# A change to a kernel

A Trainium2 kernel in raw Bass. Each change is traced through the code before it is run; then its result is given, and at the end why.

## The inputs

The reference program's inputs, by name, type and shape:

~~~text
L0_attn_x: float32 [2, 1024, 512]
L0_attn_Wq: float32 [512, 512]
L0_attn_bq: float32 [512]
L0_attn_Wk: float32 [512, 16]
L0_attn_bk: float32 [16]
L0_attn_Wv: float32 [512, 16]
L0_attn_bv: float32 [16]
L0_attn_Wo: float32 [512, 512]
L0_attn_bo: float32 [512]
L0_ffn_w_gate_up: float32 [2752, 512]
L0_ffn_w_down: float32 [512, 1376]
L1_attn_Wq: float32 [512, 512]
L1_attn_Wk: float32 [512, 128]
L1_attn_Wv: float32 [512, 128]
L1_attn_Wo: float32 [512, 512]
L1_ffn_W_base: float32 [512, 512]
L1_ffn_b_base: float32 [512]
L1_ffn_W_router: float32 [8, 512]
L1_ffn_lora_A: float32 [8, 16, 512]
L1_ffn_lora_B: float32 [8, 512, 16]
~~~

## The kernel

This version passes the check below. Parts that the changes do not touch are left out, as marked.

~~~python
from contextlib import ExitStack
import concourse.bass as bass
from concourse import mybir
ALU = mybir.AluOpType
ACT = mybir.ActivationFunctionType
BF16 = mybir.dt.bfloat16
F32 = mybir.dt.float32
F32R = mybir.dt.float32r
U32 = mybir.dt.uint32
AX_X = mybir.AxisListType.X
P = 128
B, N, D = 2, 1024, 512
T = B * N
TT = T // P
KC = D // P
CH = 512
NCH = T // CH
H, DH = 32, 16
HG = 4
NG = H // HG
KT = N // P
QC = N // CH
TPC = CH // P
F = 1376
FT = -(-F // P)
E, R = 8, 16
W_SLOTS = 3
ROUNDS = [list(range(j, min(j + W_SLOTS, FT))) for j in range(0, FT, W_SLOTS)]
# ... lines 29 to 31 left out
SLOTS = 3
GROUPS = B * NG
SP_RING, PQ = 3, 2
# ... lines 35 to 37 left out
HI_LAG = 2
PARTS = [2, 3]
ROWS = [3 * DH, 6 * DH]
# ... lines 41 to 44 left out
XN_RING = [4, TT]
NX = TPC * HG
MAX_END = [1.0, 0.95]
LAST_MAX_END = [0.42, 0.0]
AHEAD = [6, NX]
FIRST_PROJ = [7, 2]
# ... lines 51 to 56 stand in the diff
    kts = TPC * (qc + 1) if causal else KT
    return [(kt, h, max(0, kt - TPC * qc) * P if causal else 0) for kt in range(kts) for h in range(HG)]
def weight_views(t, j):
    w = width_f(j)
    gu = KC * 2 * P
    return (t[:, 0:gu].rearrange("p (q c) -> p q c", c=P)[:, :, 0:w], t[0:w, gu:gu + D])
def row0(h):
    return HALF * (h // 2)
NORMS = [(None, c, None, k) for c in range(QC) for k in (0, 2)]
def max_blocks():
    heads = (2, 0, 3, 1)
    blocks = []
    for n in range(B * NG):
        r = [[(n, c, qt, h) for qt in range(TPC) for h in heads] for c in range(QC)]
        before = [(n - 1, 1, None, None)] if n else []
        first = r[0]
        if n == GROUPS - 2:
            first = first[:2]
            for i, norm in enumerate(NORMS):
                first = first + r[0][2 + 3 * i:5 + 3 * i] + [norm]
            first = first + r[0][2 + 3 * len(NORMS):]
# ... lines 78 to 83 stand in the diff
    items = [item for block in max_blocks() for item in block]
    return items.index(NORMS[-1]) + 1
def tail_ring():
# ... lines 87 to 89 left out
def build(nc, x, wq0, bq0, wk0, bk0, wv0, bv0, wo0, bo0, wgu, wdn, wq1, wk1, wv1, wo1,
          wbase, bbase, wrt, la, lb, rcos, rsin, out):
    ctx = ExitStack()
    with ctx:
        def sb(name, shape, dt=F32):
            return ctx.enter_context(nc.sbuf_tensor(name, shape, dt))
        def sem(name):
            return ctx.enter_context(nc.semaphore(name))
        qparts = [nc.dram_tensor(f"qparts{l}", [B * H, PARTS[l] * DH, N], (F32, BF16)[l], kind="Internal").ap() for l in (0, 1)]
        kparts = [nc.dram_tensor(f"kparts{l}", [B * kv, PARTS[l] * DH, N], (F32, BF16)[l], kind="Internal").ap()
                  for l, kv in ((0, 1), (1, NG))]
        acc = sb("acc", [P, TT, D])
        xnT = sb("xnT", [P, KC, T])
        w_q = sb("w_q", [P, KC, D])
        w_kv = sb("w_kv", [P, KC, 256])
        w_o = sb("w_o", [P, KC, D])
        bias_q = sb("bias_q", [P, KC])
        bias_kv = sb("bias_kv", [2 * DH, 1])
        bias_o = sb("bias_o", [P, D])
        v_all = sb("v_all", [P, GROUPS, KT, DH + 1])
        ident = sb("ident", [P, P])
# ... lines 111 to 121 left out
        with ExitStack() as own:
            def fb(name, shape, dt=F32):
                return own.enter_context(nc.sbuf_tensor(name, shape, dt))
            GU = KC * 2 * P
# ... lines 126 to 135 left out
        NQ = KC + 1
        SLOT = HG * N // 2 + N
        PROJECTION = NQ * (2 + PARTS[0]) * CH + 2 * N
# ... lines 139 to 150 left out
        AR = 26 * 1024
# ... lines 152 to 156 left out
        used = [0]
        def region(cols, dt=F32, parts=P):
            a = used[0]
            used[0] += cols
            assert used[0] <= AR, used[0]
            v = arena[0:parts, a:a + cols]
            return v if dt == F32 else v.bitcast(dt)
# ... lines 164 to 176 stand in the diff
        gap = region(TT)
        egap = region(TT)
        esum = region(TT)
        winv = region(TT)
        wt1 = region(TT)
        wt2 = region(TT)
# ... lines 183 to 188 stand in the diff
        part0, part1 = [], []
        for m in range(NQ):
            both = region(PARTS[0] * CH)
            part0.append(both.bitcast(F32R).rearrange("p (s q) -> p s q", s=PARTS[0]))
            part1.append(both[:, 0:PARTS[1] * CH // 2].bitcast(BF16).rearrange("p (s q) -> p s q", s=PARTS[1]))
        rope_cos = region(N)
        rope_sin = region(N)
        assert used[0] == PROJECTION
        used[0] = 0
# ... lines 198 to 201 left out
        used[0] = PROJECTION + SLOTS * SLOT
# ... lines 203 to 218 left out
        def bank(i, n=1):
            return ps[:, i * CH:(i + n) * CH]
        def sems(l):
# ... lines 222 to 226 left out
            names += ((
                     "gu_ready silu_done prod_done hhi_done hid_done whi_done w_ready xhi_done xc_ready slot_free y_ready "
                     "y_evac ").split(), (
                     "hl_ready hl_sb gap_done egap_done hw_done hwT_ready hwT_sb b_ready b_evac ").split())[l]
            S = {n: sem(f"{n}_{l}") for n in names}
            S["q_out"] = [sem(f"q_out{m}_{l}") for m in range(NQ)]
            S["slot_in"] = [sem(f"slot_in{u}_{l}") for u in range(SLOTS)]
            S["m_in"] = [sem(f"m_in{c}_{l}") for c in range(QC)]
            S["o_out"] = [sem(f"o_out{c}_{l}") for c in range(QC)]
            S["raw_in"] = [sem(f"raw_in{i}_{l}") for i in range(2 - 2 * l)]
# ... lines 237 to 242 stand in the diff
        x_in = [sem(f"x_in{g}") for g in range(NCH)]
        rope_in = sem("rope_in")
        bias_in = [sem("bias_in0"), sem("bias_in1")]
        swap = [i ^ 1 for i in range(32)]
        const_a = sem("const_a")
        const_b = sem("const_b")
        iota_done = sem("iota_done")
        sel_made = sem("sel_made")
        dve_chain = sem("dve_chain")
        KVW = [DH, NG * DH]
        V_STEPS = [NCH, TT]
# ... lines 254 to 257 left out
        def _(sp):
# ... lines 259 to 263 left out
            def load_projections(l):
                S = L[l]
                wq, wk, wv = ((wq0, wk0, wv0), (wq1, wk1, wv1))[l]
                kw = KVW[l]
                r = "(k p) n -> p k n"
                sp.dma_start(w_q[:, :, :], wq.rearrange(r, p=P)).then_inc(S["wp_in"], 16)
                sp.dma_start(w_kv[:, :, 0:kw], wk.rearrange(r, p=P)).then_inc(S["wp_in"], 16)
                sp.dma_start(w_kv[:, :, kw:2 * kw], wv.rearrange(r, p=P)).then_inc(S["wp_in"], 16)
                if l == 0:
                    load_output_weight(0)
                    sp.dma_start(bias_q[:, :], bq0).then_inc(S["wp_in"], 16)
                    sp.dma_start(bias_kv[0:DH, :], bk0.rearrange("(p a) -> p a", a=1)).then_inc(S["wp_in"], 16)
                    sp.dma_start(bias_kv[DH:2 * DH, :], bv0.rearrange("(p a) -> p a", a=1)).then_inc(S["wp_in"], 16)
                    sp.dma_start(bias_o[:, :], bo0.partition_broadcast(P)).then_inc(bias_in[0], 16)
            def load_ffn0(js):
                S = L[0]
                for j in js:
# ... lines 281 to 285 left out
                    for g in range(2):
                        sp.dma_start(gu[:, :, g, 0:w], wgu[:, g * F + j * P:g * F + j * P + w].rearrange("(k p) n -> p k n", p=P)).then_inc(S["raw_in"][j % 2], 16)
                    sp.dma_start(raw[0:w, GU:GU + D], wdn[j * P:j * P + w, :]).then_inc(S["raw_in"][j % 2], 16)
# ... lines 289 to 297 stand in the diff
                with sp.Fori(0, QC) as cc:
                    for m in range(NQ):
                        sp.wait_ge(S["lo_done"], (b * QC + cc) * NQ + m + 1)
                        for s in range(PARTS[l]):
                            p = part1[m][:, s, :] if l else part0[m][:, s, :].bitcast(F32)
                            rows = slice(s * DH, (s + 1) * DH)
                            if m < KC:
                                h0 = b * H + m * (P // DH)
                                dst, src = qparts[l][h0:h0 + P // DH, rows, bass.ts(cc, CH)], p
                            elif l == 0:
                                dst, src = kparts[l][b:b + 1, rows, bass.ts(cc, CH)], p[0:DH, :]
                            else:
                                dst, src = kparts[l][b * NG:(b + 1) * NG, rows, bass.ts(cc, CH)], p
                            sp.dma_start(dst, src).then_inc(S["q_out"][m], 16)
# ... lines 312 to 338 left out
            def max_rows(l, u, c, m):
                S = L[l]
                sp.wait_ge(S["m_ready"], m + 1)
                if l:
                    for s in range(MROWS):
                        r = ROWS[1] + s
                        sp.dma_start(q_slot1[u][r:r + 1, c, :, :].rearrange("o h (t q) -> o (h t) q", q=P),
                                     negm1[c][0:NX, s, :]).then_inc(S["m_in"][c], 16)
                    return
                for t in range(2):
                    for s in range(MROWS):
                        r = HALF * t + ROWS[0] + s
                        sp.dma_start(q_slot[u][r:r + 1, c, :, :].rearrange("o h (t q) -> o (h t) q", q=P),
                                     negm0[c][t * NX // 2:(t + 1) * NX // 2, s, :].bitcast(F32)).then_inc(S["m_in"][c], 16)
            def store_o(l, n, c):
                S = L[l]
                sp.wait_ge(S["o_copied"], n * QC + c + 2)
                b = n // NG
                for h in range(HG):
                    head = n % NG * HG + h
                    r = head % (P // DH) * DH
                    sp.dma_start(xnT[r:r + DH, head // (P // DH), b * N + c * CH:b * N + (c + 1) * CH],
                                 o_sb[c][32 * h:32 * h + DH, :]).then_inc(S["o_out"][c], 16)
                    sp.dma_start(inv[head * TPC:(head + 1) * TPC, b * QC + c, :],
                                 o_sb[c][32 * h + DH:32 * h + DH + 1, :].rearrange("o (a q) -> o a q", q=P)).then_inc(S["o_out"][c], 16)
            def attention(l):
                S = L[l]
# ... lines 366 to 379 stand in the diff
                    if n + SLOTS - 1 < GROUPS:
                        sp.wait_ge(S["pv_done"], n * group_quads[l] + PQ)
                        load_slot(l, n + SLOTS - 1)
                    store_o(l, n, 0)
                    if n < GROUPS - 1:
                        max_rows(l, v, 0, (n + 1) * QC)
                    store_o(l, n, 1)
                    if l == 0 and n == 2:
                        sp.wait_ge(S["q_ready"], NCH * NQ)
# ... lines 389 to 398 left out
            load_ffn0(range(W_SLOTS, W_SLOTS + 2))
            load_projections(0)
            load_ffn0(range(W_SLOTS + 2, FT))
# ... lines 402 to 410 stand in the diff
            S = L[1]
            for t in range(TT):
                sp.wait_ge(S["y2_evac"], t + 1)
# ... lines 414 to 417 left out
        def _(pool):
            pool.memset(ident[:, :], 0.0).then_inc(const_a, 1)
# ... lines 420 to 434 left out
            pool.iota(iota8u[:, :], pattern=[[1, E]], base=0, channel_multiplier=0).then_inc(iota_done, 1)
            pool.wait_ge(iota_done, 1)
            pool.tensor_copy(iota8[:, :], iota8u[:, :]).then_inc(iota_done, 1)
            for l in (0, 1):
                S = L[l]
# ... lines 440 to 451 stand in the diff
                    stage_v(n)
                def low(c):
                    pool.wait_ge(S["xo_hi_done"], KC * (c + 1))
                    pool.tensor_tensor(xo_lo[:, c % 2, :, :], xnT[:, :, c * CH:(c + 1) * CH], xo_hi[:, c % 2, :, :].bitcast(F32),
                                       ALU.subtract).then_inc(S["xo_ready"], 1)
                at = 0
                for n in range(GROUPS):
                    for c in range(QC):
                        if c == 1 and 1 <= n <= TT // 2:
                            if n == 1:
                                pool.wait_ge(bias_in[l], 16)
                                pool.wait_ge(S["b_evac"] if l else S["y_evac"], TT if l else TT * len(ROUNDS) + 1)
                            for t in (2 * n - 2, 2 * n - 1):
                                pool.tensor_tensor(acc[:, t, :], acc[:, t, :], bias_o[:, :], ALU.add).then_inc(S["acc_biased"], 1)
# ... lines 466 to 487 left out
        def _(act):
            for l in (0, 1):
# ... lines 490 to 493 left out
                def copy_T(g):
                    for t in range(g * TPC, (g + 1) * TPC):
                        act.wait_ge(S["xn_T"], t + 1)
                        src = bank(T_BANKS[t % 4] if l else 4 + t % 4)
# ... lines 498 to 513 left out
                if l == 0:
# ... lines 515 to 538 left out
                    for r, js in enumerate(ROUNDS):
                        for c in range(NCH):
# ... lines 541 to 548 left out
                            if after:
                                w_high(ROUNDS[r + 1][0])
                            if len(js) > 2:
                                gate(r, c, 2)
                            if after:
                                for j in ROUNDS[r + 1][1:]:
                                    w_high(j)
# ... lines 556 to 564 stand in the diff
                    c, m = divmod(i, NQ)
                    rows = DH if (m == KC and l == 0) else P
                    if c:
                        act.wait_ge(S["q_out"][m], c * (16 * PARTS[l]))
                    dst = part1[m][0:rows, 0, :] if l else part0[m][0:rows, 0, :]
                    act.activation(dst, src[0:rows, :], ACT.Identity, bias=bias).then_inc(S["hi_done"], 1)
                def high_roped(i):
                    act.wait_ge(S["rope_done"], i + 1)
                    high(i, q32[i % NQ], 0.0)
                def middle(i):
# ... lines 575 to 610 stand in the diff
                def xo_high(c, k):
                    if c < QC:
                        act.wait_ge(S["x_done"], norms_through())
                    else:
                        act.wait_ge(S["on_ready"], (c - QC) * KC + k + 1)
                        act.wait_ge(S["y2_ready"], (c - 1) * TPC)
                    act.activation(xo_hi[:, c % 2, k, :], xnT[:, k, c * CH:(c + 1) * CH], ACT.Copy).then_inc(S["xo_hi_done"], 1)
                def attend():
                    local = 0
                    halves = 0
                    def copy_o(n, c, through):
                        act.wait_ge(S["pv_done"], through + PQ)
                        act.wait_ge(S["o_out"][c], (n + 1) * O_BYTES)
                        act.activation(o_sb[c], bank(7), ACT.Copy).then_inc(S["o_copied"], 1)
# ... lines 625 to 653 left out
        def _(dve):
# ... lines 655 to 691 left out
            for l in (0, 1):
                S = L[l]
                if l == 0:
# ... lines 695 to 699 left out
                    def w_low(j):
                        n = j % W_SLOTS
                        dve.wait_ge(S["whi_done"], 2 * (j + 1))
                        last = None
                        for raw, hi, lo in zip(weight_views(w_raw[:, j % 2, :], j), weight_views(w_hi[:, n, :], j),
                                               weight_views(w_lo[:, n, :], j)):
                            last = dve.tensor_tensor(lo, raw, hi.bitcast(F32), ALU.subtract)
# ... lines 707 to 746 left out
                                dve.tensor_tensor(acc[:, t, :], acc[:, t, :], bank(4 + t % TPC), ALU.add).then_inc(S["y_evac"], 1)
# ... lines 748 to 752 left out
                else:
# ... lines 754 to 786 left out
                    dve.tensor_tensor(gate, gate1, gate2, ALU.add).then_inc(dve_chain, 1)
                    made[0] += 1
                    dve.wait_ge(dve_chain, made[0])
                    for t in range(TT):
# ... lines 791 to 804 stand in the diff
                    c, m = divmod(i, NQ)
                    pos = slice(c % QC * CH, (c % QC + 1) * CH)
                    dve.wait_ge(S["q32_ready"], i + 1)
                    chained(dve.stream_shuffle(rest[m], q32[m], swap))
                    wait_chain()
                    chained(dve.tensor_tensor(q32[m], q32[m], rope_cos[:, pos], ALU.mult))
                    chained(dve.tensor_tensor(rest[m], rest[m], rope_sin[:, pos], ALU.mult))
                    wait_chain()
                    dve.tensor_tensor(q32[m], q32[m], rest[m], ALU.add).then_inc(S["rope_done"], 1)
                def lower(i):
                    m = i % NQ
                    rows = DH if m == KC else P
                    dve.wait_ge(S["hi_done"], i + 1)
                    dve.wait_ge(S["q32_ready"], i + 1)
                    dve.tensor_tensor(part0[m][0:rows, 1, :], q32[m][0:rows, :], part0[m][0:rows, 0, :].bitcast(F32),
                                      ALU.subtract).then_inc(S["lo_done"], 1)
                def remainder(i):
                    m = i % NQ
                    dve.wait_ge(S["hi_done"], i + 1)
                    dve.tensor_tensor(rest[m], q32[m], part1[m][:, 0, :], ALU.subtract).then_inc(S["rest_ready"], 1)
                def lowest(i):
# ... lines 826 to 849 stand in the diff
                    if n is None:
                        o = xnT[:, h:h + 2, c * CH:(c + 1) * CH]
                        dve.tensor_tensor(o, o, src.rearrange("p (k q) -> p k q", k=2), ALU.mult).then_inc(S["x_done"], 1)
                        return
                    if qt is not None:
                        dve.tensor_reduce(maxes[c][:, h * TPC + qt:h * TPC + qt + 1], src[:, 0:max_width(l == 1, c, qt)],
                                          AX_X, ALU.max).then_inc(S["x_done"], 1)
                        return
                    if n:
                        dve.wait_ge(S["m_in"][c], n * (16 * M_DMAS[l]))
                    low_in = negm1[c][0:NX, 0, :] if l else negm0[c][0:NX, 0, :].bitcast(F32)
                    negm = negm1 if l else negm0
                    mt = src[0:NX, 0:P]
                    dve.tensor_scalar(negm[c][0:NX, 0, :], mt, -1.0, None, ALU.mult).then_inc(S["mhi_done"], 1)
                    dve.wait_ge(S["mhi_done"], n * QC + c + 1)
                    dve.scalar_tensor_tensor(negm[c][0:NX, 1, :], mt, -1.0, low_in, ALU.mult,
# ... lines 866 to 880 stand in the diff
                def norm(c):
                    for k in range(KC):
                        r = ring.index(("norm", c, k))
                        dve.wait_ge(S["norm_ready"], c - QC + 1)
                        o = xnT[:, k, c * CH:(c + 1) * CH]
                        dve.tensor_tensor(o, o, bank(3 + r % 4), ALU.mult).then_inc(S["on_ready"], 1)
# ... lines 887 to 890 left out
                def evac(t0, t1):
                    for t in range(t0, t1):
                        src = bank(3 + ring.index(("tile", t // TPC, t)) % 4)
                        dve.wait_ge(S["acc_biased"], t + 1)
                        dve.wait_ge(S["y2_ready"], t + 1)
                        if l == 0:
                            dve.tensor_tensor(acc[:, t, :], acc[:, t, :], src, ALU.add).then_inc(S["y2_evac"], 1)
# ... lines 898 to 931 left out
        def _(pe):
# ... lines 933 to 937 left out
            for l in (0, 1):
                S = L[l]
                def transpose_x(t):
# ... lines 941 to 944 left out
                    for k in range(KC):
                        last = pe.transpose(dst[:, k * P:(k + 1) * P], xn[l][t % XN_RING[l]][:, k * P:(k + 1) * P], ident[:, :])
                    last.then_inc(S["xn_T"], 1)
                if l == 0:
                    for t in range(TPC):
                        transpose_x(t)
                    pe.sem_inc(S["hid_done"], 1)
                    pe.sem_inc(S["y_evac"], 1)
                    def chunk_of_round(r, js, c):
                        p = c % 2
                        base = NCH * W_SLOTS * r + c * len(js)
                        def down(n):
# ... lines 957 to 961 left out
                            for t in range(TPC):
                                q = slice(t * P, (t + 1) * P)
                                last = passes(bank(4 + t), h_hi[0:w, n % 2, q], h_lo[0:w, n % 2, q], w_hi[0:w, n, GU:GU + D],
# ... lines 965 to 970 left out
                        for n, j in enumerate(js):
# ... lines 972 to 974 left out
                            for g in range(2):
                                for k in range(KC):
                                    f0 = (2 * k + g) * P
                                    last = passes(bank(2 * g + n % 2)[0:w, :], w_hi[:, n, f0:f0 + w], w_lo[:, n, f0:f0 + w],
                                                  x_hi[:, p, k, :], x_lo[:, p, k, :], k == 0, k == KC - 1)
                            last.then_inc(S["gu_ready"], 1)
                            if n == 0 and r == 0 and c < NCH - 1:
                                pe.wait_ge(S["y_evac"], c * TPC + 1)
# ... lines 983 to 990 left out
                else:
                    def lora_in(g):
                        for t in range(g * TPC, (g + 1) * TPC):
                            pe.wait_ge(S["xnT_ready"], t + 1)
                            if t < 4:
                                pe.wait_ge(L[0]["y2_evac"], TT)
                            else:
                                pe.wait_ge(S["hl_sb"], t - 3)
                            for k in range(KC):
                                last = pe.matmul(bank(3 + t % 4)[:, 0:E * R + E], xnT[:, k, t * P:(t + 1) * P], w_ar[:, k, :],
                                                 start=(k == 0), stop=(k == KC - 1))
# ... lines 1002 to 1008 stand in the diff
                    for g in range(1, NCH):
# ... lines 1010 to 1078 stand in the diff
                            rows = slice(32 * k, 32 * (k + 1))
                            mm = pe.matmul(dst[:, a * P:(a + 1) * P], sel[rows, a, :], inv[rows, c, :], start=True, stop=True,
                                           tile_position=(32 * k, 0))
# ... lines 1082 to 1090 left out
                def tail_step(step):
# ... lines 1092 to 1109 left out
                    last = passes(dst, xo_hi[:, c % 2, k, q], xo_lo[:, c % 2, k, q], wo_hi[:, k, :], wo_lo[:, k, :], k == 0, k == KC - 1)
# ... lines 1111 to 1114 left out
                blocks = max_blocks()
                items_in_all = sum(len(b) for b in blocks)
                starts = [sum(len(b) for b in blocks[:n]) for n in range(GROUPS)]
                def max_piece(j, n, c, qt, h, k0, k1, w):
                    dst = bank(3 + 2 * (j % 2), 2)
                    if n is None:
                        pe.wait_ge(S["inv_ready"], 1)
                        pe.wait_ge(S["x_done"], j - 1)
                        broadcast([dst[:, 0:CH], dst[:, CH:2 * CH]], c, h).then_inc(S["x_ready"], 1)
                        return
                    if k0 == 0 and j >= 2:
                        pe.wait_ge(S["x_done"], j if (n, c, qt) == (GROUPS - 1, 1, None) else j - 1)
                    if qt is None:
                        pe.transpose(dst[0:NX, 0:P], maxes[c], ident[:, :]).then_inc(S["x_ready"], 1)
                        return
                    u = n % SLOTS
                    if causal:
                        last = pe.matmul(dst[:, k0:k1], q_slot1[u][0:ROWS[1], c, h, qt * P:(qt + 1) * P], k_slot1[u][0:ROWS[1], k0:k1],
                                         start=True, stop=k1 < w)
                        if k1 == w:
                            last = pe.matmul(dst[:, w - P:w], identb[:, :], mask_qk[:, :], start=False, stop=True)
                    else:
                        r = row0(h)
                        last = pe.matmul(dst[:, k0:k1], q_slot[u][r:r + ROWS[0], c, h % 2, qt * P:(qt + 1) * P].bitcast(F32R),
                                         k_slot[u][r:r + ROWS[0], k0:k1].bitcast(F32R), start=True, stop=True, tile_position=(r, 0))
                    if k1 == w:
                        last.then_inc(S["x_ready"], 1)
                def pieces(n, lo, hi):
                    r = []
                    for e, item in enumerate(blocks[n]):
                        if lo <= e < hi:
                            w = 1 if item[2] is None else max_width(causal, item[1], item[2])
                            r += [(starts[n] + e,) + item + (k0, min(w, k0 + CH), w) for k0 in range(0, w, CH)]
                    return r
                def cut(n):
                    return blocks[n].index((n, 0, None, None)) + AHEAD[l] - 1
                def pace(todo):
                    cost = [900 if item[1] is None else 0 if item[3] is None else w + 100 for *item, k0, k1, w in todo]
                    at, before = [], 0
                    for (*item, k0, k1, w), c in zip(todo, cost):
                        at.append(before + (0 if causal else c * k0 // w))
                        before += c if k1 == w else 0
                    return [OFFSET[l] + a * MAX_END[l] * group_items / max(1, before) for a in at]
                def first_piece(piece):
# ... lines 1159 to 1164 stand in the diff
                    masked = 0
                    def pv_quad():
                        quad = [pending.pop(0) for _ in range(HG)]
# ... lines 1168 to 1170 left out
                        for idx, _, n, c, kt, h, q0, nkt in quad:
                            if kt == 0 and h == 0:
                                pe.wait_ge(S["o_copied"], n * QC + c + 1)
                            mm = pe.matmul(bank(7)[32 * h:32 * h + DH + 1, q0:CH], v_slot[n % SLOTS][:, kt, :], prob[idx % P_RING][:, q0:CH],
                                           start=(kt == 0), stop=(kt == nkt - 1), tile_position=(0, 32 * h))
                        mm.then_inc(S["pv_done"], 1)
                    for n in range(GROUPS):
                        u = n % SLOTS
                        has_next = n < GROUPS - 1
                        pe.wait_ge(S["v_slot_ready"], n + 1 + SLOTS)
# ... lines 1181 to 1187 left out
                        done = 0
# ... lines 1189 to 1217 left out
                                        if tail_at < before_end:
                                            tail_step(tail_at)
                                            tail_at += 1
# ... lines 1221 to 1230 stand in the diff
def kernel(**inputs):
    import numpy as _np
    import concourse.bacc as _bacc
# ... lines 1234 to 1263 left out
~~~

## The check

Each version is built for the chip and then run in the instruction-level simulator with its race detector on. The run must end, and the outputs must be finite and agree with the reference within bounds. A version can fail by a data race, a semaphore race, a deadlock, NaN or inf, wrong values, a read of memory that it has not written, or a refusal by the build. The simulator fills memory that was never written with NaN and refuses most reads of bytes that still belong to an earlier tile.

## Change 1, to the kernel above

~~~diff
--- before.py
+++ after.py
@@ -51,6 +51,11 @@
 STEPS_PER_QUAD = 3
 O_BYTES = 128
 T_BANKS = (0, 1, 2, 7)
+HWT_RING = 8
+ROPE_AT = {0: 0, 1: 1, 2: 2, 3: 3, 4: 4, 5: 5, 7: 6, 9: 7, 12: 8, 15: 9}
+PRODUCT_AT = {1: 5, 4: 6, 7: 7, 10: 8, 13: 9}
+FIRST_MAX_AT = [12, 14]
+MAX_PER_PRODUCT = [3, 6]
 def width_f(j):
     return min(P, F - j * P)
 def main_items(causal, qc):
@@ -78,6 +83,13 @@
         blocks.append(first[:2] + before + first[2:] + r[1][:2] + [(n, 0, None, None)] + r[1][2:])
     blocks[-1].append((B * NG - 1, 1, None, None))
     return blocks
+def maxima_behind(l, i, count):
+    lo = max(0, i - FIRST_MAX_AT[l]) * MAX_PER_PRODUCT[l]
+    hi = max(0, i + 1 - FIRST_MAX_AT[l]) * MAX_PER_PRODUCT[l]
+    return (min(lo, count), count if i == NCH * (KC + 1) - 1 else min(hi, count))
+def values_behind(i):
+    first = QC * (KC + 1)
+    return [(max(0, j - first) + max(0, j - first - 4)) for j in (i, i + 1)]
 def max_width(causal, qc, qt):
     return (TPC * qc + qt + 1) * P if causal else N
 def norms_through():
@@ -164,13 +176,14 @@
         used[0] = XN1
         xn = [[xn0[:, 4 + i, :] for i in range(XN_RING[0])], [region(D) for _ in range(XN_RING[1])]]
         res = xn[1][0:8]
-        used[0] = 0
+        used[0] = AR - 2 * KC * D
         w_base = region(KC * D).rearrange("p (k f) -> p k f", k=KC)
         w_ar = region(KC * (E * R + E)).rearrange("p (k f) -> p k f", k=KC)
         w_lb = region(D)
+        used[0] = PROJECTION
         hl = region(TT * (E * R + E)).rearrange("p (t f) -> p t f", t=TT)
         hw = region(TT * E * R).rearrange("p (t f) -> p t f", t=TT)
-        hwT = region(TT * P).rearrange("p (t f) -> p t f", t=TT)
+        hwT = region(HWT_RING * P).rearrange("p (t f) -> p t f", t=HWT_RING)
         top = region(TT * 8).rearrange("p (t f) -> p t f", t=TT)
         topi = region(TT * 8, U32).rearrange("p (t f) -> p t f", t=TT)
         topf = region(TT * 2).rearrange("p (t f) -> p t f", t=TT)
@@ -183,6 +196,7 @@
         gate1 = region(TT * E).rearrange("p (t f) -> p t f", t=TT)
         gate2 = region(TT * E).rearrange("p (t f) -> p t f", t=TT)
         gate = region(TT * E).rearrange("p (t f) -> p t f", t=TT)
+        assert used[0] <= PROJECTION + (SLOTS - 1) * SLOT
         used[0] = 0
         q32 = [region(CH) for _ in range(NQ)]
         rest = [region(CH) for _ in range(NQ)]
@@ -237,6 +251,7 @@
             S["stored"] = [sem(f"stored{i}_{l}") for i in range(8 * l)]
             S["wo_in"] = sem(f"wo_in_{l}")
             S["wf_in"] = sem(f"wf_in_{l}")
+            S["wr_in"] = sem(f"wr_in_{l}")
             S["wp_in"] = sem(f"wp_in_{l}")
             return S
         L = [sems(0), sems(1)]
@@ -289,9 +304,9 @@
             def load_ffn1():
                 S = L[1]
                 r = "(k p) n -> p k n"
+                sp.dma_start(w_ar[:, :, 0:E * R], la.rearrange(r, p=P)).then_inc(S["wr_in"], 16)
+                sp.dma_start(w_ar[:, :, E * R:E * R + E], wrt.rearrange(r, p=P)).then_inc(S["wr_in"], 16)
                 sp.dma_start(w_base, wbase.rearrange(r, p=P)).then_inc(S["wf_in"], 16)
-                sp.dma_start(w_ar[:, :, 0:E * R], la.rearrange(r, p=P)).then_inc(S["wf_in"], 16)
-                sp.dma_start(w_ar[:, :, E * R:E * R + E], wrt.rearrange(r, p=P)).then_inc(S["wf_in"], 16)
                 sp.dma_start(w_lb, lb).then_inc(S["wf_in"], 16)
             def store_parts(l, b):
                 S = L[l]
@@ -366,14 +381,15 @@
                 store_parts(l, 0)
                 for m in range(NQ):
                     sp.wait_ge(S["q_out"][m], 16 * PARTS[l] * QC)
-                sp.wait_ge(S["v_slot_ready"], SLOTS)
+                sp.wait_ge(S["v_slot_ready"], 1)
                 load_slot(l, 0)
                 store_parts(l, 1)
+                max_rows(l, 0, 0, 0)
+                sp.wait_ge(S["v_slot_ready"], SLOTS)
                 for n in range(1, SLOTS - 1):
                     load_slot(l, n)
                 for m in range(NQ):
                     sp.wait_ge(S["q_out"][m], 16 * PARTS[l] * NCH)
-                max_rows(l, 0, 0, 0)
                 for n in range(GROUPS):
                     u, v = n % SLOTS, (n + 1) % SLOTS
                     max_rows(l, u, 1, n * QC + 1)
@@ -402,9 +418,8 @@
             for l in (0, 1):
                 S = L[l]
                 if l == 1:
-                    sp.wait_ge(L[0]["o_copied"], GROUPS * QC + 1)
+                    sp.wait_ge(L[0]["y2_ready"], TT)
                     load_ffn1()
-                    sp.wait_ge(L[0]["y2_ready"], TT)
                     sp.dma_start(rope_cos, rcos).then_inc(rope_in, 16)
                     sp.dma_start(rope_sin, rsin).then_inc(rope_in, 16)
                 attention(l)
@@ -440,12 +455,13 @@
                 pool.wait_ge(S["lo_done"], NQ)
                 for u in range(SLOTS):
                     if l:
+                        if u == 1:
+                            pool.wait_ge(S["b_ready"], TT)
                         pool.memset(k_slot1[u][ROWS[1]:ROWS[1] + MROWS, :], 1.0).then_inc(S["v_slot_ready"], 1)
                     else:
                         pool.tensor_copy(k_slot[u].bitcast(F32R), v_all[:, 0, 0, DH:DH + 1].to_broadcast([P, N])).then_inc(S["v_slot_ready"], 1)
                 pool.wait_ge(S["v_slot_ready"], SLOTS)
                 pool.wait_ge(S["v_done"], V_STEPS[l])
-                pool.wait_ge(S["lo_done"], NCH * NQ)
                 def stage_v(n):
                     pool.tensor_copy(v_slot[n % SLOTS], v_all[:, n if l else n // NG, :, :]).then_inc(S["v_slot_ready"], 1)
                 for n in range(SLOTS):
@@ -556,9 +572,6 @@
                 else:
                     act.wait_ge(S["gap_done"], 1)
                     act.activation(egap, gap, ACT.Exp).then_inc(S["egap_done"], 1)
-                    for t in range(TT):
-                        act.wait_ge(S["hwT_ready"], t + 1)
-                        act.activation(hwT[:, t, :], bank(t % 2)[:, 0:P], ACT.Copy).then_inc(S["hwT_sb"], 1)
                 if l == 0:
                     act.wait_ge(S["wp_in"], 16 * 6)
                 def high(i, src, bias):
@@ -575,36 +588,57 @@
                     m = i % NQ
                     act.wait_ge(S["rest_ready"], i + 1)
                     act.activation(part1[m][:, 1, :], rest[m], ACT.Copy).then_inc(S["mid_done"], 1)
-                for i in range(NCH * NQ):
+                def whole(i):
                     c, m = divmod(i, NQ)
-                    rows = 2 * DH if (m == KC and l == 0) else P
                     if c:
                         act.wait_ge(S["rest_ready"] if l else S["lo_done"], i - NQ + 1)
                     act.wait_ge(S["q_ready"], i + 1)
+                    src = bank(i % 3)
                     if l == 0:
+                        rows = 2 * DH if m == KC else P
                         bias = bias_q[:, m:m + 1] if m < KC else bias_kv[:, 0:1]
-                        high(i, bank(m), bias if m < KC else bias_kv[0:DH, 0:1])
-                        act.activation(q32[m][0:rows, :], bank(m)[0:rows, :], ACT.Identity, bias=bias).then_inc(S["q32_ready"], 1)
+                        high(i, src, bias if m < KC else bias_kv[0:DH, 0:1])
+                        act.activation(q32[m][0:rows, :], src[0:rows, :], ACT.Identity, bias=bias).then_inc(S["q32_ready"], 1)
                     else:
-                        act.activation(q32[m], bank(m), ACT.Copy).then_inc(S["q32_ready"], 1)
-                        if i >= HI_LAG:
-                            high_roped(i - HI_LAG)
-                        if i > HI_LAG:
-                            middle(i - HI_LAG - 1)
-                if l:
-                    for i in range(NCH * NQ - HI_LAG, NCH * NQ):
-                        high_roped(i)
-                        middle(i - 1)
-                    middle(NCH * NQ - 1)
-                for t in range(TT if l else 0):
+                        act.activation(q32[m], src, ACT.Copy).then_inc(S["q32_ready"], 1)
+                def split(i):
+                    if HI_LAG <= i < NCH * NQ + HI_LAG:
+                        high_roped(i - HI_LAG)
+                    if i > HI_LAG:
+                        middle(i - HI_LAG - 1)
+                def copy_hwT(t):
+                    act.wait_ge(S["hwT_ready"], t + 1)
+                    act.activation(hwT[:, t % HWT_RING, :], bank(7)[:, 0:P], ACT.Copy).then_inc(S["hwT_sb"], 1)
+                def copy_v(t):
                     b, kt = divmod(t, KT)
                     act.wait_ge(S["v_ready"], t + 1)
-                    src = bank(5 + t % 3)[:, 0:KVW[l]].rearrange("p (h d) -> p h d", h=NG)
+                    src = bank(7)[:, 0:KVW[1]].rearrange("p (h d) -> p h d", h=NG)
                     act.activation(v_all[:, b * NG:(b + 1) * NG, kt, 0:DH], src, ACT.Copy).then_inc(S["v_done"], 1)
+                if l == 0:
+                    for i in range(NCH * NQ):
+                        whole(i)
+                else:
+                    for i in range(NQ):
+                        whole(i)
+                    copy_hwT(0)
+                    for t in range(TT):
+                        if t < TT - 1:
+                            copy_hwT(t + 1)
+                        if t in PRODUCT_AT:
+                            whole(PRODUCT_AT[t])
+                        if t in ROPE_AT:
+                            split(ROPE_AT[t])
+                    for i in range(QC * NQ, NCH * NQ):
+                        whole(i)
+                        for t in range(*values_behind(i)):
+                            copy_v(t)
+                        split(i)
+                    for i in range(NCH * NQ, NCH * NQ + HI_LAG + 1):
+                        split(i)
                 items = [main_items(l == 1, c) for c in range(QC)]
                 group_items = per_group[l]
-                for m in range(NQ):
-                    act.wait_ge(S["q_out"][m], 16 * PARTS[l] * NCH)
+                act.wait_ge(S["lo_done"], NCH * NQ)
+                act.wait_ge(S["v_ready"], V_STEPS[l])
                 for c in range(QC):
                     act.sem_inc(S["o_out"][c], O_BYTES)
                 act.sem_inc(S["p_ready"], SP_RING)
@@ -791,14 +825,11 @@
                         g = gate[:, t, :].rearrange("p (e o) -> p e o", o=1).to_broadcast([P, E, R])
                         dve.tensor_tensor(hw[:, t, :].rearrange("p (e r) -> p e r", e=E),
                                           hl[:, t, 0:E * R].rearrange("p (e r) -> p e r", e=E), g, ALU.mult).then_inc(S["hw_done"], 1)
-                    for t in range(TT):
-                        dve.wait_ge(S["b_ready"], t + 1)
-                        dve.tensor_tensor(acc[:, t, :], acc[:, t, :], bank(2 + t % 6), ALU.add).then_inc(S["b_evac"], 1)
                 if l:
                     dve.wait_ge(rope_in, 32)
                 def take_v(c):
                     dve.wait_ge(S["v_ready"], c + 1)
-                    src = bank(5 + c % 3)[:, 0:2 * DH * TPC].rearrange("p (t d) -> p t d", t=TPC)
+                    src = bank(7)[:, 0:2 * DH * TPC].rearrange("p (t d) -> p t d", t=TPC)
                     k0 = c % QC * TPC
                     dve.tensor_copy(v_all[:, c // QC, k0:k0 + TPC, 0:DH], src[:, :, DH:2 * DH]).then_inc(S["v_done"], 1)
                 def rope(i):
@@ -826,24 +857,6 @@
                     m = i % NQ
                     dve.wait_ge(S["mid_done"], i + 1)
                     dve.tensor_tensor(part1[m][:, 2, :], rest[m], part1[m][:, 1, :], ALU.subtract).then_inc(S["lo_done"], 1)
-                for i in range(NCH * NQ):
-                    if l:
-                        rope(i)
-                        if i >= HI_LAG:
-                            remainder(i - HI_LAG)
-                        if i > HI_LAG:
-                            lowest(i - HI_LAG - 1)
-                    else:
-                        lower(i)
-                        if i >= NQ and i % NQ == 0:
-                            take_v(i // NQ - 1)
-                if l:
-                    for i in range(NCH * NQ - HI_LAG, NCH * NQ):
-                        remainder(i)
-                        lowest(i - 1)
-                    lowest(NCH * NQ - 1)
-                if l == 0:
-                    take_v(NCH - 1)
                 def maximum(j, n, c, qt, h):
                     src = bank(3 + 2 * (j % 2), 2)
                     dve.wait_ge(S["x_ready"], j + 1)
@@ -866,15 +879,49 @@
                                              ALU.subtract).then_inc(S["m_ready"], 1)
                     dve.wait_ge(S["m_ready"], n * QC + c + 1)
                     dve.sem_inc(S["x_done"], 1)
+                def base_evac(t):
+                    dve.wait_ge(S["b_ready"], t + 1)
+                    dve.tensor_tensor(acc[:, t, :], acc[:, t, :], bank(3 + t % 4), ALU.add).then_inc(S["b_evac"], 1)
+                def roped(i):
+                    if i < NCH * NQ:
+                        rope(i)
+                    if HI_LAG <= i < NCH * NQ + HI_LAG:
+                        remainder(i - HI_LAG)
+                    if i > HI_LAG:
+                        lowest(i - HI_LAG - 1)
+                first = max_blocks()[0]
+                count = first.index((0, 0, None, None)) + AHEAD[l] - 1
+                done = 0
+                def first_maxima(i, done):
+                    for j in range(*maxima_behind(l, i, min(count, len(first)))):
+                        maximum(j, *first[j])
+                        done += 1
+                    return done
+                if l:
+                    for t in range(TT):
+                        if t in ROPE_AT:
+                            roped(ROPE_AT[t])
+                        base_evac(t)
+                    for i in range(QC * NQ, NCH * NQ):
+                        roped(i)
+                        done = first_maxima(i, done)
+                    for i in range(NCH * NQ, NCH * NQ + HI_LAG + 1):
+                        roped(i)
+                else:
+                    for i in range(NCH * NQ):
+                        lower(i)
+                        if i >= NQ and i % NQ == 0:
+                            take_v(i // NQ - 1)
+                        done = first_maxima(i, done)
+                    take_v(NCH - 1)
                 def invert(c0, c1, groups):
                     for c in range(c0, c1):
                         dve.wait_ge(S["o_out"][c % QC], (groups + 1) * O_BYTES)
                     dve.reciprocal(inv[:, c0:c1, :], inv[:, c0:c1, :]).then_inc(S["inv_ready"], 1)
-                done = 0
                 for n, block_ in enumerate(max_blocks()):
                     if n == GROUPS - 4:
                         invert(0, QC, NG)
-                    for item in block_:
+                    for item in block_[done if n == 0 else 0:]:
                         maximum(done, *item)
                         done += 1
                 ring = tail_ring()
@@ -1002,7 +1049,7 @@
                             last.then_inc(S["hl_ready"], 1)
                     for t in range(3 * TPC):
                         transpose_x(t)
-                    pe.wait_ge(S["wf_in"], 16 * 4)
+                    pe.wait_ge(S["wr_in"], 16 * 2)
                     lora_in(0)
                     for t in range(3 * TPC, TT):
                         transpose_x(t)
@@ -1010,69 +1057,22 @@
                         lora_in(g)
                     pe.wait_ge(S["hl_sb"], TT)
                     def base_product(t):
-                        if t >= 6:
-                            pe.wait_ge(S["b_evac"], t - 5)
+                        if t >= 4:
+                            pe.wait_ge(S["b_evac"], t - 3)
                         for k in range(KC):
-                            pe.matmul(bank(2 + t % 6), xnT[:, k, t * P:(t + 1) * P], w_base[:, k, :], start=(k == 0), stop=False)
+                            pe.matmul(bank(3 + t % 4), xnT[:, k, t * P:(t + 1) * P], w_base[:, k, :], start=(k == 0), stop=False)
+                    def transpose_hw(t):
+                        pe.wait_ge(S["hw_done"], t + 1)
+                        if t:
+                            pe.wait_ge(S["hwT_sb"], t)
+                        pe.transpose(bank(7)[:, 0:P], hw[:, t, :], ident[:, :]).then_inc(S["hwT_ready"], 1)
                     def lora_product(t):
                         pe.wait_ge(S["hwT_sb"], t + 1)
-                        pe.matmul(bank(2 + t % 6), hwT[:, t, :], w_lb, start=False, stop=True).then_inc(S["b_ready"], 1)
-                    for t in range(6):
-                        base_product(t)
-                    for t in range(TT):
-                        pe.wait_ge(S["hw_done"], t + 1)
-                        if t >= 2:
-                            pe.wait_ge(S["hwT_sb"], t - 1)
-                        pe.transpose(bank(t % 2)[:, 0:P], hw[:, t, :], ident[:, :]).then_inc(S["hwT_ready"], 1)
-                        if t >= 1:
-                            lora_product(t - 1)
-                        if 3 <= t < TT - 3:
-                            base_product(t + 3)
-                    lora_product(TT - 1)
+                        pe.matmul(bank(3 + t % 4), hwT[:, t % HWT_RING, :], w_lb, start=False, stop=True).then_inc(S["b_ready"], 1)
                 pe.wait_ge(S["wp_in"], 16 * (6 if l == 0 else 3))
-                if l == 0:
-                    pe.wait_ge(S["hid_done"], NCH * FT + 1)
-                else:
-                    pe.wait_ge(S["b_evac"], TT)
-                kw = KVW[l]
-                def transpose_v(c):
-                    pe.wait_ge(S["q32_ready"], (c + 1) * NQ)
-                    if c >= 3:
-                        pe.wait_ge(S["v_done"], c - 2)
-                    for t in range(TPC):
-                        last = pe.transpose(bank(5 + c % 3)[:, 2 * DH * t:2 * DH * (t + 1)], q32[KC][0:2 * DH, t * P:(t + 1) * P],
-                                            ident[0:2 * DH, 0:2 * DH])
-                    last.then_inc(S["v_ready"], 1)
-                for c in range(NCH):
-                    for m in range(NQ):
-                        if c:
-                            pe.wait_ge(S["q32_ready"], (c - 1) * NQ + m + 1)
-                        elif l == 0 and m == KC:
-                            pe.wait_ge(S["y_evac"], TT * len(ROUNDS) + 1)
-                        for k in range(KC):
-                            wide = P if m < KC or l else 2 * kw
-                            w = w_q[:, k, m * P:(m + 1) * P] if m < KC else w_kv[:, k, 0:wide]
-                            last = pe.matmul(bank(m)[0:wide, :], w, xnT[:, k, c * CH:(c + 1) * CH],
-                                             start=(k == 0), stop=(k == KC - 1))
-                        last.then_inc(S["q_ready"], 1)
-                        if l == 0 and c and m == 0:
-                            transpose_v(c - 1)
-                if l == 0:
-                    transpose_v(NCH - 1)
-                for t in range(TT if l else 0):
-                    if t >= 3:
-                        pe.wait_ge(S["v_done"], t - 2)
-                    for k in range(KC):
-                        last = pe.matmul(bank(5 + t % 3)[:, 0:kw], xnT[:, k, t * P:(t + 1) * P], w_kv[:, k, kw:2 * kw],
-                                         start=(k == 0), stop=(k == KC - 1))
-                    last.then_inc(S["v_ready"], 1)
-                pe.wait_ge(S["v_done"], V_STEPS[l])
-                pe.wait_ge(S["q32_ready"], NCH * NQ)
                 causal = l == 1
                 items = [main_items(causal, c) for c in range(QC)]
                 group_items = per_group[l]
-                pe.sem_inc(S["o_copied"], 1)
-                pe.sem_inc(S["pv_done"], PQ)
                 def broadcast(dsts, c, k0):
                     for a in range(TPC):
                         for k, dst in enumerate(dsts, k0):
@@ -1159,6 +1159,76 @@
                     j, n = piece[:2]
                     if n is not None and j == starts[n] and piece[5] == 0:
                         pe.wait_ge(S["slot_in"][n % SLOTS], (n // SLOTS + 1) * (16 * 12))
+                if l == 0:
+                    pe.wait_ge(S["hid_done"], NCH * FT + 1)
+                kw = KVW[l]
+                def transpose_v(c):
+                    pe.wait_ge(S["q32_ready"], (c + 1) * NQ)
+                    if c:
+                        pe.wait_ge(S["v_done"], c)
+                    else:
+                        pe.wait_ge(S["y_evac"], TT * len(ROUNDS) + 1)
+                    for t in range(TPC):
+                        last = pe.transpose(bank(7)[:, 2 * DH * t:2 * DH * (t + 1)], q32[KC][0:2 * DH, t * P:(t + 1) * P],
+                                            ident[0:2 * DH, 0:2 * DH])
+                    last.then_inc(S["v_ready"], 1)
+                def value_product(t):
+                    pe.wait_ge(*((S["v_done"], t) if t else (S["hwT_sb"], TT)))
+                    for k in range(KC):
+                        last = pe.matmul(bank(7)[:, 0:kw], xnT[:, k, t * P:(t + 1) * P], w_kv[:, k, kw:2 * kw],
+                                         start=(k == 0), stop=(k == KC - 1))
+                    last.then_inc(S["v_ready"], 1)
+                def product(i):
+                    c, m = divmod(i, NQ)
+                    if i >= 3:
+                        pe.wait_ge(S["q32_ready"], i - 2)
+                    for k in range(KC):
+                        wide = P if m < KC or l else 2 * kw
+                        w = w_q[:, k, m * P:(m + 1) * P] if m < KC else w_kv[:, k, 0:wide]
+                        last = pe.matmul(bank(i % 3)[0:wide, :], w, xnT[:, k, c * CH:(c + 1) * CH],
+                                         start=(k == 0), stop=(k == KC - 1))
+                    last.then_inc(S["q_ready"], 1)
+                first = pieces(0, 0, cut(0))
+                def first_maxima(i):
+                    lo, hi = maxima_behind(l, i, min(cut(0), len(blocks[0])))
+                    for piece in first:
+                        if lo <= piece[0] < hi:
+                            if piece[0] == 0 and piece[6] == 0:
+                                pe.wait_ge(S["slot_in"][0], 16 * 12)
+                                pe.wait_ge(*((S["b_evac"], TT) if l else (S["y_evac"], TT * len(ROUNDS) + 1)))
+                            max_piece(*piece)
+                if l == 0:
+                    for i in range(NCH * NQ):
+                        product(i)
+                        if i >= NQ and i % NQ == 0:
+                            transpose_v(i // NQ - 1)
+                        first_maxima(i)
+                    transpose_v(NCH - 1)
+                else:
+                    pe.wait_ge(S["wf_in"], 16 * 2)
+                    for i in range(3):
+                        product(i)
+                        base_product(i)
+                    for i in range(3, NQ):
+                        product(i)
+                    transpose_hw(0)
+                    for t in range(TT):
+                        if t < TT - 1:
+                            transpose_hw(t + 1)
+                        lora_product(t)
+                        if t < TT - 3:
+                            base_product(t + 3)
+                        if t in PRODUCT_AT:
+                            product(PRODUCT_AT[t])
+                    for i in range(QC * NQ, NCH * NQ):
+                        product(i)
+                        for t in range(*values_behind(i)):
+                            value_product(t)
+                        first_maxima(i)
+                pe.wait_ge(S["v_done"], V_STEPS[l])
+                pe.wait_ge(S["q32_ready"], NCH * NQ)
+                pe.sem_inc(S["o_copied"], 1)
+                pe.sem_inc(S["pv_done"], PQ)
                 def attend():
                     pending = []
                     local = 0
@@ -1221,10 +1291,6 @@
                     while pending:
                         pv_quad()
                     return tail_at
-                pe.wait_ge(S["slot_in"][0], 16 * 12)
-                pe.wait_ge(S["v_slot_ready"], SLOTS)
-                for piece in pieces(0, 0, cut(0)):
-                    max_piece(*piece)
                 for step in range(attend(), steps_in_all):
                     tail_step(step)
                 pe.wait_ge(S["o_copied"], GROUPS * QC + 1)
~~~

### Trace

1. Hunks in order.
 - Constants: `HWT_RING`, `ROPE_AT`, `PRODUCT_AT`, `FIRST_MAX_AT`, `MAX_PER_PRODUCT`; helpers `maxima_behind`, `values_behind`.
 - Arena: `w_base/w_ar/w_lb` start at AR - 4096; `hl..gate` start at PROJECTION; `hwT` shrinks to 8 tiles; a space assert is added.
 - Semaphore `wr_in`; `load_ffn1` splits its counts between `wr_in` and `wf_in`.
 - SP: slot 0 loads after `v_slot_ready` 1; `max_rows(l,0,0,0)` moves up; `load_ffn1` waits for `y2_ready` TT.
 - Pool: waits for `b_ready` TT at u == 1; its `lo_done` NCH*NQ wait goes.
 - ACT: `whole`, `split`, `copy_hwT`, `copy_v`; banks i % 3 and 7; a new layer-1 order.
 - DVE: `base_evac`, `roped`, `first_maxima`, interleaved.
 - PE: `base_product` on banks 3 to 6, `transpose_hw` and values on bank 7, products on banks 0 to 2, early maxima on banks 3 to 6.

2. Space. T = 2048, TT = 16, KC = 4, NQ = 5. `w_base` 2048 + `w_ar` 544 + `w_lb` 512 = 3104 columns from 22528, ending at 25632 of 26624. PROJECTION = 5*4*512 + 2048 = 12288 and SLOT = 3072. `hl` 2176 + `hw` 2048 + `hwT` 1024 + `top`, `topi` 256 + `topf` 32 + six of 16 (96) + three gates 384 = 6016, ending at 18304. The assert's limit is 12288 + 6144 = 18432, 128 columns (512 bytes) above. The new assert holds. What else lies at 22528 and where XN1 starts are in left-out lines.

3. Weight loads. `wr_in` receives two DMAs, and PE waits for 16*2. `wf_in` receives `w_base` and `w_lb`, and PE waits for 16*2 before the first `base_product`. Each semaphore is awaited only at its full total. The Trainium skill's DMA page says that only the full 16 per DMA means the data has landed, so these counts are right.

4. Layer 0, PE banks. Products use banks 0 to 2 after `hid_done` NCH*FT+1. The old wait on `y_evac` guarded bank 4; banks 3 to 6 are now first touched by the maxima, which begin with `pe.wait_ge(*((S["b_evac"], TT) if l else (S["y_evac"], TT * len(ROUNDS) + 1)))`. Bank 7 is first used by `transpose_v(0)`, which waits for the same `y_evac` total. For product 3 on bank 0, `q32_ready` 1 says that ACT finished reading product 0: `high` comes before the q32 activation on ACT's strict FIFO. The removed wait is covered.

5. Layer 0, can the early maxima stall the projection? Item (0,0,None,None) is at index 18, so count = 18 + 5 = 23. With `FIRST_MAX_AT[0]` = 12 and 3 per product, i = 12 gives 0..2, i = 18 gives 18..20 and i = 19 gives 21..22, on PE and on DVE alike. PE after product 12 waits for `slot_in[0]`. SP needs `lo_done` 10, which `lower(9)` gives with no maximum before it, and `v_slot_ready` 1. Once slot 0 is requested, SP goes on to `store_parts(0,1)`, which feeds ACT's `q_out` wait of 144 at i = 15. `max_rows` needs `m_ready` 1, given behind i = 18. No cycle shows in layer 0.

6. Layer 1, overlay of slot 0 by `hw`. Columns 14464 to 15360 hold `hw` tiles 0 to 6. Pool's memset for u = 0 waits for `lo_done` 5, that is `lowest(4)` in `roped(7)`, at t = 9 on DVE, behind `base_evac(8)` and its `b_ready` 9. PE has then transposed tiles 0 to 9. The suspicion closes; slots 1 and 2 follow `b_ready` TT.

7. Layer 1, ring of `hwT`. `copy_hwT(t)` writes slot t % 8 after `hwT_ready` t + 1. For t = 8, PE issued `transpose_hw(8)` in its iteration t = 7, after `lora_product(6)`, and slot 0's reader is `lora_product(0)`. The Trainium skill's TensorE page states that matmuls start and complete in program order, so the reader is done.

8. Layer 1, first trips on ACT. Before the t loop, `whole(0)` to `whole(4)` run with c = 0, so without the rest wait, giving `q32_ready` 5; then `copy_hwT(0)`.
 - t = 0: `copy_hwT(1)`; 0 is not in `PRODUCT_AT`; `split(0)` does nothing, since HI_LAG = 2.
 - t = 1: `copy_hwT(2)`; `PRODUCT_AT[1]` = 5, so `whole(5)`. Only afterwards would `split(ROPE_AT[1])` = `split(1)` come, also empty.
 - t = 2 would bring `split(2)`, the first to call `high_roped(0)`.

9. What does `whole(5)` wait for? c, m = 1, 0, so `act.wait_ge(S["rest_ready"] if l else S["lo_done"], i - NQ + 1)` asks for `rest_ready` ≥ 1. The printed incrementer is `remainder`, on DVE: `remainder(0)` begins with `dve.wait_ge(S["hi_done"], i + 1)`, so `hi_done` ≥ 1. `hi_done` is raised in `high`, which in layer 1 is reached only through `high_roped`. The first such call sits in `split(2)`, on ACT behind `whole(5)`.

10. Can DVE get there otherwise? At t = 0 `roped(0)` does `rope(0)` and then `base_evac(0)`; at t = 1 `rope(1)` and `base_evac(1)`. At t = 2 `roped(2)` runs `rope(2)` and stops in `remainder(0)` on `hi_done` 1. ACT is a strict FIFO by the Trainium skill, so `high_roped(0)` cannot overtake the blocked `whole(5)`. Cycle: ACT `whole(5)` needs DVE `remainder(0)`, which needs ACT `high_roped(0)`.

11. Could a pre-increment break it? The wait i - NQ + 1 equals exactly the number of remainders that must be finished before q32[m] is overwritten (remainder 0 for i = 5). An initial increment of `rest_ready` would have made the old wait one too weak, so the counting itself speaks against one. No printed line adds to `rest_ready` or `hi_done` elsewhere. In the old order `high_roped(0)` came at i = 2, before product 5; the new order postpones all splits until after `whole(5)`.

12. PE is drawn in as well. `lora_product(2)`, `base_product(5)` and the transposes up to 3 can go, but `lora_product(3)` needs `hwT_sb` 4, since `copy_hwT(3)` also stands behind `whole(5)`. Pool waits for `lo_done` 5 and SP for `lo_done` 1.

13. Remaining: steady state from i = 10. `whole(i)` wants `remainder(i-5)`, in `roped(i-3)`, which needs `high_roped(i-5)`, in `split(i-3)`, already earlier on ACT. That part is consistent; only the spacing at t = 1 breaks.

14. Weighing. The arena overlays depend partly on unseen lines, but those printed close. The cycle at `whole(5)` is met on every schedule, early in layer 1, and does not depend on timing. The forecast is a deadlock: ACT on `rest_ready_1`, DVE on `hi_done_1`.

Verdict before the run: it deadlocks (chance of passing: 4 in 100).

### Result

The version failed with a data race.

~~~text
RaceCondition: Single-core race (core 0)
READ(slots) without proper synchronization with prior op WRITE(slots) which is Pool instruction #20, but this READ is only synchronized with Pool instructions through #12.
Prior Instruction I-1800 :  PL TensorCopy wait:S[lo_done_0]>=5 out=[dt.float32r@slots_set+8192:[[9216, 128], [1, 1024]]] in=[dt.float32@v_all_set+16:[[2176, 128], [0, 1024]]]  update:S[v_slot_ready_0]++1
Current Instruction I-13582 :  PE Matmult out=[dt.float32@ps_set+1536:[[4096, 128], [1, 512]]] in=[dt.float32r@slots_set+598016:[[9216, 48], [1, 512]], dt.float32r@slots_set+595968:[[9216, 48], [1, 128]]] start_tensor_calc=True stop_tensor_calc=True tile_size=(64, 128) tile_position=(64, 0) 
~~~

## Trying a fix

PE's matmul reads `slots` at element 598016, partition 64, column 8192. Pool #20, whose wait on `lo_done_0` marks it as the u = 0 copy, wrote that `k_slot`. PE is ordered only through Pool #12. The read's output, column 1536, is bank 3: piece 0, head 2. A piece is `(j, n, c, qt, h, k0, k1, w)`, so the added `piece[6] == 0` tests k1, which is never 0; the waits on `slot_in[0]` and `y_evac` or `b_evac` never run. Index 5, as `first_piece` uses, restores both in both layers. A repair must order PE behind slot 0's load, not just Pool's fill. Separately, steps 9 and 10 hold: `whole(5)` at t = 1 precedes `split(2)`. Its product must move to t = 3, since at t = 2 `whole` still precedes `split`.

~~~diff
--- before.py
+++ after.py
@@ -54,5 +54,5 @@
 HWT_RING = 8
 ROPE_AT = {0: 0, 1: 1, 2: 2, 3: 3, 4: 4, 5: 5, 7: 6, 9: 7, 12: 8, 15: 9}
-PRODUCT_AT = {1: 5, 4: 6, 7: 7, 10: 8, 13: 9}
+PRODUCT_AT = {3: 5, 4: 6, 7: 7, 10: 8, 13: 9}
 FIRST_MAX_AT = [12, 14]
 MAX_PER_PRODUCT = [3, 6]
@@ -1194,5 +1194,5 @@
                     for piece in first:
                         if lo <= piece[0] < hi:
-                            if piece[0] == 0 and piece[6] == 0:
+                            if piece[0] == 0 and piece[5] == 0:
                                 pe.wait_ge(S["slot_in"][0], 16 * 12)
                                 pe.wait_ge(*((S["b_evac"], TT) if l else (S["y_evac"], TT * len(ROUNDS) + 1)))
~~~

Piece 0 has k0 = 0, so PE now waits for all twelve loads of slot 0 and for the bank evacuations. Neither needs a later maximum. At t = 3, `split(2)` is already issued, so `remainder(0)` can release `whole(5)`; `rope(5)` comes at t = 5, and products 6 to 9 keep their places behind remainders 1 to 4. The remaining risk is the removed `q_out` waits on ACT, whose safety depends on left-out overlays and attention lines. Chance of passing: 70 in 100.

The patched version passed the check.

The run confirms the restored waits and the new order together; neither edit ran alone, so the layer 1 cycle is not proven by a run, and the patched version was not run on a chip. It cures the fault and keeps the change, giving up only product 5's place two trips earlier. "Its product must move to t = 3" is too strong: with product 5 at t = 2, calling `split` before `whole` on ACT also breaks the cycle by the printed lines.

## Why change 1 failed

The rule comes from the code: a guard's waits count only from the first item for which its test holds. `pieces` puts `k0` at index 5. Before the change an unconditional `pe.wait_ge(S["slot_in"][0], 16 * 12)`, then `v_slot_ready` at `SLOTS`, protected these reads. Layer 1's rule: ACT must issue `high_roped(0)` before `whole(5)`.

On a chip (not run) PE could likewise read slot 0 before its data lands; the Trainium skill says engines are ordered only by semaphores.

The trace in hindsight. Step 4 gave a false reason: it said the maxima "begin with" the `y_evac` wait, taking the enclosing `if` as true at the first piece. Step 5 repeated this with "PE after product 12 waits for `slot_in[0]`". Step 4's conclusion on `y_evac` still holds, since `transpose_v(0)`, behind `product(5)`, waits for the same total earlier on PE; what nothing replaced was the `slot_in` wait. Step 5's `q_out` wait at i = 15 is 3 * 16 * 2 = 96 in layer 0; 144 is the layer 1 figure.

Step 6 placed slot 0 at the lowest columns. The message puts group 0's queries at 595968 - 64 * 9216 = 6144, the last third of `slots`, so `hw` tiles 0 to 6 do not lie in slot 0.

The cycle of steps 8 to 11 follows from the printed lines but sits in layer 1, behind the layer 0 race, so step 14 ranked it wrongly. No run met it by itself; the patched version lacks it, since `split(2)` at t = 2 now precedes `whole(5)` at t = 3.

To carry over. When unconditional waits move under a condition on a tuple index, count the tuple's fields and evaluate the condition for the first item before crediting the waits.
